# A change to a kernel

A Trainium2 kernel in Tile for eight cores. Each change is traced through the code before it is run; then its result is given, and at the end why.

## The inputs

From the reference program:

~~~python
kernel_name = 'mk_vit_tower_postln_d1_tok_img256_r4_409163'
~~~

The reference program's inputs, by name, type and shape, before any split over the cores:

~~~text
x: bfloat16 [8, 64, 128, 64]
L0_tok_W: bfloat16 [64, 1152]
L0_ffn_router_w: bfloat16 [8, 64]
L0_ffn_w1: bfloat16 [8, 64, 64]
L0_ffn_b1: bfloat16 [8, 64]
L0_ffn_w2: bfloat16 [8, 64, 64]
L0_ffn_b2: bfloat16 [8, 64]
~~~

## The kernel

This version passes the check below.

~~~python
import math
import numpy as np
import concourse.bass as bass
from concourse import mybir
F32 = mybir.dt.float32
BF = mybir.dt.bfloat16
AF = mybir.ActivationFunctionType
OP = mybir.AluOpType
AX = mybir.AxisListType
ALL = [list(range(8))]
C = 64
NT = 8
E = 8
OW = 65
VW = 66
NORM_FLOOR = 1e-24
LN_EPS = 1e-5
LN_SHIFT = 24
SYM = (1, 2, 3)
def input_shard_spec():
    return {"x": (("core_a", "core_b", "hbm"), None, None, None)}
def bc(ap, n):
    k = len(ap.shape)
    return ap.unsqueeze(k).to_broadcast([*ap.shape, n])
def dft_rows():
    import ml_dtypes
    p, f = np.arange(16), np.arange(9)
    ang = 2 * np.pi * np.outer(f, p) / 16
    d = np.concatenate([np.cos(ang), -np.sin(ang)]) / 4.0
    hi = d.astype(ml_dtypes.bfloat16)
    lo = (d - hi.astype(np.float64)).astype(ml_dtypes.bfloat16)
    rows = np.zeros((4, 32, 2, 16), ml_dtypes.bfloat16)
    rows[:, :18, 0], rows[:, :18, 1] = hi, lo
    return rows.reshape(128, 32)
def kernel(tc, ins, outs):
    nc = tc.nc
    x, W = ins["x"], ins["L0_tok_W"]
    rw, w1, b1, w2, b2 = (ins["L0_ffn_" + k] for k in ("router_w", "w1", "b1", "w2", "b2"))
    out = outs[0]
    dft = nc.inline_tensor(dft_rows(), name="dft_rows")
    pid = nc.partition_id()
    pool_pid = nc.gpsimd.partition_id()
    with (
        tc.tile_pool(name="const", bufs=1) as cp,
        tc.tile_pool(name="work", bufs=1) as wp,
        tc.tile_pool(name="e", bufs=6) as ep,
        tc.tile_pool(name="pss", bufs=2, space=bass.MemoryType.PSUM) as pss,
        tc.tile_pool(name="pso", bufs=1, space=bass.MemoryType.PSUM) as pso,
    ):
        nc.scalar.preload_act_table_set("natural_log_exp_and_others")
        wr = cp.tile([128, 16, C], BF, name="wr")
        wv = W[:, :].rearrange("(g d) (r c) -> g r d c", g=4, c=C)
        dsb = cp.tile([128, 2, 16], BF, name="dsb")
        nc.gpsimd.dma_start(out=dsb[:].rearrange("p a b -> p (a b)"), in_=dft[:, :])
        for g in range(4):
            (nc.sync if g % 2 == 0 else nc.scalar).dma_start(out=wr[32 * g : 32 * g + 18], in_=wv[g])
        xt = wp.tile([128, 72, C], BF, name="xt")
        for a, b in ((0, 24), (24, 48), (48, 72)):
            bb = min(b, 64)
            nc.sync.dma_start(out=xt[0:64, a:b, :], in_=x[0, :, a:b, :])
            nc.scalar.dma_start(out=xt[64:128, a:bb, :], in_=x[0, :, 64 + a : 64 + bb, :])
        w1d = cp.tile([128, E, C], BF, name="w1d")
        w1v = w1[:, :, :].rearrange("e d h -> d e h")
        w2p = cp.tile([128, 4, C], BF, name="w2p")
        b2s = cp.tile([8, C], BF, name="b2s")
        b1r = cp.tile([4, 128], BF, name="b1r")
        rwr = cp.tile([8, 2, C], BF, name="rwr")
        warm = cp.tile([128, 512], BF, name="warm")
        nc.vector.memset(warm[:], 0.0)
        eps = cp.tile([128, 1], F32, name="eps")
        nc.vector.memset(eps[:], LN_EPS * 2.0**LN_SHIFT)
        shift = cp.tile([128, 1], F32, name="shift")
        nc.vector.memset(shift[:], 0.5 * LN_SHIFT * math.log(2.0))
        vm = wp.tile([128, NT, VW], BF, name="vm")
        nc.vector.memset(vm[:, :, C : C + 1], 5.0)
        idt = cp.tile([128, 128], BF, name="idt")
        nc.gpsimd.memset(idt[:], 0.0)
        nc.gpsimd.affine_select(
            out=idt[:], in_=idt[:], compare_op=OP.not_equal, fill=1.0, base=0, pattern=[[-1, 128]], channel_multiplier=1
        )
        send = [wp.tile([128, 8, 4 * OW], BF, name=f"send{b}") for b in range(2)]
        for b in range(2):
            nc.gpsimd.memset(send[b][:], 0.0)
        nc.gpsimd.dma_start(out=w1d[0:64], in_=w1v)
        nc.gpsimd.dma_start(out=w1d[64:128], in_=w1v)
        nc.gpsimd.dma_start(out=w2p[:], in_=w2[:, :, :].rearrange("(k e) h d -> (e h) k d", e=2))
        nc.gpsimd.dma_start(out=b2s[:], in_=b2[:, :])
        nc.gpsimd.dma_start(out=b1r[:], in_=b1[:, :].rearrange("(k e) h -> k (e h)", e=2))
        nc.gpsimd.dma_start(out=rwr[:, 0, :], in_=rw[:, :])
        nc.gpsimd.dma_start(out=rwr[:, 1, :], in_=rw[:, :])
        res2 = cp.tile([128, C], BF, name="res2")
        nc.gpsimd.tensor_add(out=res2[:], in0=idt[:, 0:64], in1=idt[:, 64:128])
        nc.gpsimd.tensor_scalar(out=res2[:], in0=res2[:], scalar1=2.0, scalar2=1.0, op0=OP.mult, op1=OP.mult)
        sel = cp.tile([8, E, C], BF, name="sel")
        nc.gpsimd.tensor_copy(sel[:], bc(idt[0:8, 0:8], C))
        def rsqrt(dst, src, bias=0.0):
            nc.scalar.activation(dst, src, AF.Ln, scale=float(2**LN_SHIFT), bias=bias)
            nc.scalar.activation(dst, dst, AF.Exp, scale=-0.5, bias=shift[:])
        h = wp.tile([128, NT, C], F32, name="h")
        f = wp.tile([128, NT, C], F32, name="f")
        ss = wp.tile([128, NT], F32, name="ss")
        rn = wp.tile([128, NT], F32, name="rn")
        mx = wp.tile([128, NT], F32, name="mx")
        negm = wp.tile([128, NT], F32, name="negm")
        em = wp.tile([128, NT], F32, name="em")
        sq = wp.tile([128, NT, C], F32, name="sq")
        vp = wp.tile([128, NT, OW], BF, name="vp")
        ftd = wp.tile([128, NT, 128], BF, name="ftd")
        mine = wp.tile([128, 4, 128], BF, name="mine")
        def ks(ap, hf):
            return ap.rearrange("p (a k) d -> p a k d", a=2)[:, :, 2 * hf : 2 * hf + 2]
        def ks2(ap, hf):
            return ap.rearrange("p (a k) -> p a k", a=2)[:, :, 2 * hf : 2 * hf + 2]
        def keep_warm(n, tag="ro"):
            wps = pso.tile([128, 512], F32, name="wps", tag=tag)
            for _ in range(n):
                nc.tensor.matmul(wps[:], lhsT=warm[:, 0:128], rhs=warm[:], start=True, stop=True)
        weff = cp.tile([128, 16, C], BF, name="weff")
        xq = wp.tile([128, 8, 9, C], BF, name="xq")
        def fold():
            psw = [pss.tile([128, 2, 512], F32, name="psw", tag="s") for _ in range(2)]
            for d in range(16):
                for part in range(2):
                    for g in range(4):
                        rows = slice(32 * g, 32 * g + 18)
                        nc.tensor.matmul(
                            psw[g // 2][0:64, g % 2, d * 16 : d * 16 + 16],
                            lhsT=wr[rows, d, :],
                            rhs=dsb[rows, part, :],
                            start=(part == 0),
                            stop=(part == 1),
                        )
            for g2 in range(2):
                src = psw[g2][0:64, :, 0:256].rearrange("c g (d p) -> c p g d", p=16)
                for hf in range(2):
                    dst = weff[64 * hf : 64 * hf + 64, :, 32 * g2 : 32 * g2 + 32].rearrange(
                        "c p (g d) -> c p g d", g=2
                    )
                    if hf == 0 and g2 == 0:
                        nc.vector.tensor_copy(dst, src)
                    else:
                        nc.scalar.copy(dst, src)
        def regroup(m0, m1):
            if m1 == 9:
                nc.vector.tensor_copy(xt[64:128, 64:72, :], xt[64:128, 63:64, :].to_broadcast([64, 8, C]))
            nc.vector.tensor_copy(
                xq[:, :, m0:m1, :], xt[:, 8 * m0 : 8 * m1, :].rearrange("c (m q) v -> c q m v", q=8)
            )
        def embed(hf):
            psh = pss.tile([128, 2, 8, C], F32, name="psh", tag="s")
            for kk in range(2):
                for p in range(16):
                    for th in range(2):
                        rows = slice(th * 64, th * 64 + 64)
                        m0 = 2 * (2 * hf + kk) + p // 8
                        nc.tensor.matmul(
                            psh[:, th, kk, :],
                            lhsT=xq[rows, p % 8, m0 : m0 + 2, :].rearrange("c m v -> c (m v)"),
                            rhs=weff[rows, p, :],
                            start=(p == 0),
                            stop=(p == 15),
                        )
            return psh[:, :, 0:2, :]
        def square(hf, hp):
            nc.scalar.activation(ks(sq[:], hf), hp, AF.Square)
            nc.vector.reduce_sum(out=ks2(ss[:], hf), in_=ks(sq[:], hf), axis=AX.X)
            nc.vector.tensor_scalar_max(ks2(ss[:], hf), ks2(ss[:], hf), NORM_FLOOR)
            rsqrt(ks2(rn[:], hf), ks2(ss[:], hf))
        def normalize(hf, hp):
            nc.vector.tensor_mul(ks(vm[:, :, 0:C], hf), hp, bc(ks2(rn[:], hf), C))
            nc.scalar.copy(ks(h[:], hf), hp)
        def flip(hf):
            pst = pso.tile([128, 2, 2, 128], BF, name="pst", tag=("t", "y0")[hf])
            for th in range(2):
                for k in range(2):
                    for u in range(2):
                        nc.tensor.transpose(
                            pst[64 * u : 64 * u + 64, th, k, :], vm[:, 4 * th + 2 * hf + k, 0:C], idt[:]
                        )
            nc.vector.tensor_copy(
                ftd[:].rearrange("p (a k) d -> p a k d", a=2)[:, :, 2 * hf : 2 * hf + 2], pst[:]
            )
        fall = wp.tile([128, 8, 512], BF, name="fall")
        vall = wp.tile([128, 8, NT * VW], BF, name="vall")
        frel = [wp.tile([128, 4, 128], BF, name=f"frel{d}") for d in SYM]
        fswap = [wp.tile([128, 4, 128], BF, name=f"fswap{d}") for d in SYM]
        f4 = wp.tile([128, NT, 128], BF, name="f4")
        v4 = wp.tile([128, NT, VW], BF, name="v4")
        def pull(d, eng, me):
            slot = bass.ds((me + d) % 8, 1)
            eng.dma_start(
                out=frel[d - 1][:].rearrange("p q t -> p (q t)"), in_=fall[:, slot, :].rearrange("p r f -> p (r f)")
            )
        def pull_swapped(d):
            slot = bass.ds((pid + d) % 8, 1)
            for up in range(2):
                nc.sync.dma_start(
                    out=fswap[d - 1][64 * up : 64 * up + 64].rearrange("p q t -> p (q t)"),
                    in_=fall[64 - 64 * up : 128 - 64 * up, slot, :].rearrange("p r f -> p (r f)"),
                )
        negm4 = wp.tile([128, NT], F32, name="negm4")
        em4 = wp.tile([128, NT], F32, name="em4")
        vp4 = wp.tile([128, NT, OW], BF, name="vp4")
        oacc = wp.tile([128, NT, OW], F32, name="oacc")
        ysave = [wp.tile([128, 4, OW], F32, name=f"ysave{d}") for d in SYM]
        units, state = [], {}
        def unit(d, *blocks):
            units.append((d, blocks))
            return len(units) - 1
        own = [unit(0, (t, 0), (t, 1)) for t in range(NT)]
        wide = {d: [unit(d, (t, 0), (t, 1)) for t in range(4)] for d in SYM}
        tall = {(d, c): [unit(d, (t, c), (t + 1, c)) for t in (4, 6)] for d in SYM for c in range(2)}
        four = [[unit(4, (t, c), (t + 1, c)) for t in (0, 2, 4, 6)] for c in range(2)]
        def qk(n):
            d, blocks = units[n]
            sc = pss.tile([128, 1024], F32, name="sc", tag="s")
            for u, (t, c) in enumerate(blocks):
                rows = slice(64 * u, 64 * u + 64)
                if d in (0, 4):
                    mov = ftd[rows, 4 * c : 4 * c + 4, :]
                else:
                    mov = (frel if u == c else fswap)[d - 1][rows]
                nc.tensor.matmul(
                    sc[:, 512 * u : 512 * u + 512],
                    lhsT=(f4 if d == 4 else ftd)[rows, t, :],
                    rhs=mov.rearrange("p q t -> p (q t)"),
                    start=True,
                    stop=True,
                )
            e = ep.tile([128, NT, 128], BF, name="e")
            ef = e[:].rearrange("p c t -> p (c t)")
            bias = negm4 if d == 4 else negm
            if blocks[0][0] == blocks[1][0]:
                t = blocks[0][0]
                nc.scalar.activation(ef, sc[:], AF.Exp, bias=bias[:, t : t + 1])
            else:
                for u, (t, c) in enumerate(blocks):
                    cols = slice(512 * u, 512 * u + 512)
                    nc.scalar.activation(ef[:, cols], sc[:, cols], AF.Exp, bias=bias[:, t : t + 1])
            state[n] = [e, None]
        def sums(c, total):
            return [pso.tile([128, 4, OW], F32, name=f"y{c}", tag=f"y{c}"), 0, total]
        def columns(n, acc):
            d, blocks = units[n]
            e = state[n][0]
            for u, (t, c) in enumerate(blocks):
                y = acc[c]
                for o in range(4):
                    nc.tensor.matmul(
                        y[0][:, o, :],
                        lhsT=e[:, 4 * u + o, :],
                        rhs=(vp4 if d == 4 else vp)[:, t, :],
                        start=(y[1] == 0),
                        stop=(y[1] >= y[2] - 4),
                        skip_group_check=True,
                    )
                    y[1] += 1
        def turn(n):
            e = state[n][0]
            tp = pso.tile([128, NT, 128], BF, name="tp", tag="t")
            for c in range(NT):
                nc.tensor.transpose(tp[:, c, :], e[:, c, :], idt[:])
            et = ep.tile([128, NT, 128], BF, name="et")
            nc.vector.tensor_copy(et[:], tp[:])
            state[n][1] = et
        def rows_(n):
            d, blocks = units[n]
            et = state[n][1]
            one = blocks[0][0] == blocks[1][0]
            ro = pso.tile([128, 2, OW], F32, name="ro", tag="ro")
            for u, (t, c) in enumerate(blocks):
                for o in range(4):
                    k = 4 * c + o
                    nc.tensor.matmul(
                        ro[:, 0 if one else u, :],
                        lhsT=et[:, 4 * u + o, :],
                        rhs=vall[:, bass.ds((pid + d) % 8, 1), k * VW : k * VW + OW].rearrange("p r w -> p (r w)"),
                        start=(u == 0 and o == 0),
                        stop=(o == 3 and (u == 1 or not one)),
                        skip_group_check=True,
                    )
            for u in range(1 if one else 2):
                t = blocks[u][0]
                nc.vector.scalar_tensor_tensor(
                    out=oacc[:, t, :], in0=ro[:, u, :], scalar=em[:, t : t + 1], in1=oacc[:, t, :], op0=OP.mult, op1=OP.add
                )
        def slot(b, d):
            return send[b][:, bass.ds((pid + d) % 8, 1), :].rearrange("p r w -> p (r w)")
        def process(pair, acc, late, between=(), close=None, mid=None, early=False):
            a, b = pair
            turn(a)
            if late is not None:
                rows_(late)
            columns(a, acc)
            for n in between[:1]:
                qk(n)
            columns(b, acc)
            if mid is not None:
                mid()
            if early:
                close()
            turn(b)
            rows_(a)
            if close is not None and not early:
                close()
            for n in between[1:]:
                qk(n)
        b1t = cp.tile([128, 4], F32, name="b1t")
        rwt = cp.tile([128, 8], BF, name="rwt")
        got = [wp.tile([128, 8, 4 * OW], BF, name=f"got{b}") for b in range(2)]
        u = wp.tile([128, NT, C], F32, name="u")
        h1 = wp.tile([128, NT, C], F32, name="h1")
        hl = wp.tile([128, NT, 2, C], BF, name="hl")
        stat6 = wp.tile([128, NT, 6], F32, name="stat6")
        mv = wp.tile([128, NT, 2], F32, name="mv")
        rstd = wp.tile([128, NT], F32, name="rstd")
        ht = [wp.tile([128, 512], BF, name=f"ht{b}") for b in range(2)]
        g = [wp.tile([128, 4, 512], BF, name=f"g{b}") for b in range(2)]
        g2 = [wp.tile([128, 4, 512], BF, name=f"g2{b}") for b in range(2)]
        lg = wp.tile([128, NT, E], F32, name="lg")
        top = wp.tile([128, NT, 8], F32, name="top")
        pr = wp.tile([128, NT, E], F32, name="pr")
        den = wp.tile([128, NT, E], F32, name="den")
        keep = wp.tile([128, NT, E], F32, name="keep")
        tot = wp.tile([128, NT], F32, name="tot")
        two = wp.tile([128, NT], F32, name="two")
        comb = wp.tile([128, NT, E], BF, name="comb")
        ct = [wp.tile([8, 512], BF, name=f"ct{b}") for b in range(2)]
        cen = wp.tile([128, NT, C], F32, name="cen")
        zo = wp.tile([128, 2, 4 * C], BF, name="zo")
        full = [wp.tile([128, 8, 4 * C], BF, name=f"full{b}") for b in range(2)]
        half = [slice(0, 4), slice(4, 8)]
        def small_weights():
            pt = pso.tile([128, 1024], BF, name="pt", tag="ro")
            nc.tensor.transpose(pt[:, 0:4], b1r[:], idt[0:4, 0:4])
            nc.tensor.transpose(pt[:, 4:12], rwr[:].rearrange("e r d -> e (r d)"), idt[0:8, 0:8])
            nc.vector.tensor_copy(b1t[:], pt[:, 0:4])
            nc.vector.tensor_copy(rwt[:], pt[:, 4:12])
        def exchange(b):
            with tc.collective(replica_groups=ALL, shared_outs=[got[b][:]], sems=1) as cc:
                cc.remote_dma_broadcast_einops(
                    got[b][:], send[b][:], remote_sem=cc.sems[0], rearrange="R p S f -> S p R f"
                )
                cc.wait_inc(cc.sems[0], 16, acquire=[got[b][:]])
        def combine(b, y):
            for d in SYM:
                nc.tensor.matmul(
                    y[0][:].rearrange("p o w -> p (o w)"),
                    lhsT=idt[:],
                    rhs=got[b][:, bass.ds((pid + 8 - d) % 8, 1), :].rearrange("p r w -> p (r w)"),
                    start=False,
                    stop=(d == SYM[-1]),
                    skip_group_check=True,
                )
            nc.vector.tensor_add(out=oacc[:, half[b], :], in0=oacc[:, half[b], :], in1=y[0][:])
        def blend(b):
            s = half[b]
            nc.vector.tensor_mul(u[:, s], f[:, s], oacc[:, s, C : C + 1].to_broadcast([128, 4, C]))
            nc.vector.tensor_add(out=u[:, s], in0=u[:, s], in1=oacc[:, s, 0:C])
        def squares(b):
            for t in range(4 * b, 4 * b + 4):
                nc.scalar.activation(sq[:, t], u[:, t], AF.Square, accum_out=ss[:, t : t + 1])
        def floor(b):
            s = half[b]
            nc.vector.scalar_tensor_tensor(
                out=two[:, s], in0=oacc[:, s, C], scalar=NORM_FLOOR, in1=oacc[:, s, C], op0=OP.mult, op1=OP.mult
            )
            nc.vector.tensor_max(ss[:, s], ss[:, s], two[:, s])
        def stats(src, b):
            s = half[b]
            for t in range(4):
                nc.vector.bn_stats(out=stat6[:, 4 * b + t, :], in_=src[:, t, :])
            for t in range(4):
                nc.vector.bn_aggr(out=mv[:, 4 * b + t, :], in_=stat6[:, 4 * b + t, :])
        def residual(b):
            s = half[b]
            eng = nc.gpsimd if b == 0 else nc.vector
            eng.tensor_mul(u[:, s], u[:, s], bc(rn[:, s], C))
            eng.tensor_add(out=u[:, s], in0=u[:, s], in1=h[:, s])
        def center(src, b, eng=nc.vector):
            s = half[b]
            eng.tensor_sub(out=cen[:, s], in0=src, in1=mv[:, s, 0:1].to_broadcast([128, 4, C]))
        def scale_rows(b):
            s = half[b]
            eng = nc.gpsimd if b == 0 else nc.vector
            eng.tensor_mul(h1[:, s], cen[:, s], bc(rstd[:, s], C))
            eng.tensor_copy(hl[:, s, 0, :], h1[:, s])
            eng.tensor_sub(out=hl[:, s, 1, :], in0=h1[:, s], in1=hl[:, s, 0, :])
        def tokens(b):
            psx = pso.tile([128, 4, 128], BF, name="psx", tag="t")
            for t in range(4):
                nc.tensor.transpose(psx[:, t, :], hl[:, 4 * b + t].rearrange("p r d -> p (r d)"), idt[:])
            nc.vector.tensor_copy(
                ht[b][:].rearrange("p (t a v) -> p t a v", a=2, v=C),
                psx[:].rearrange("p t w -> p (t w)").rearrange("p (a t v) -> p t a v", a=2, v=C),
            )
        def route_in(b):
            s = half[b]
            psl = pso.tile([128, 4, E], F32, name="psl", tag="ro")
            for t in range(4):
                nc.tensor.matmul(
                    psl[:, t, :], lhsT=ht[b][:, t * 128 : t * 128 + 128], rhs=rwt[:], start=True, stop=True
                )
            nc.vector.tensor_copy(lg[:, s], psl[:])
            for t in range(4 * b, 4 * b + 4):
                nc.vector.max(out=top[:, t, :], in_=lg[:, t, :])
            nc.vector.tensor_sub(out=pr[:, s], in0=lg[:, s], in1=top[:, s, 0:1].to_broadcast([128, 4, E]))
            nc.vector.tensor_tensor(
                out=keep[:, s], in0=lg[:, s], in1=top[:, s, 1:2].to_broadcast([128, 4, E]), op=OP.is_ge
            )
        def route_exp(b):
            s = half[b]
            if b == 0:
                nc.scalar.activation(pr[:, s], pr[:, s], AF.Exp)
            else:
                nc.scalar.activation(pr[:, s], pr[:, s], AF.Tanh, scale=0.5)
        def route_out(b):
            s = half[b]
            if b == 1:
                nc.vector.tensor_scalar(
                    out=den[:, s], in0=pr[:, s], scalar1=-1.0, scalar2=1.0, op0=OP.mult, op1=OP.add
                )
                nc.vector.reciprocal(den[:, s], den[:, s])
                nc.vector.scalar_tensor_tensor(
                    out=pr[:, s], in0=pr[:, s], scalar=1.0, in1=den[:, s], op0=OP.add, op1=OP.mult
                )
            nc.vector.tensor_mul(keep[:, s], keep[:, s], pr[:, s])
            nc.vector.reduce_sum(out=tot[:, s], in_=pr[:, s], axis=AX.X)
            nc.vector.reduce_sum(out=two[:, s], in_=keep[:, s], axis=AX.X)
        def route_end(b):
            s = half[b]
            nc.vector.scalar_tensor_tensor(
                out=two[:, s], in0=tot[:, s], scalar=1e-12, in1=two[:, s], op0=OP.mult, op1=OP.max
            )
            nc.vector.reciprocal(two[:, s], two[:, s])
            nc.vector.tensor_mul(comb[:, s], keep[:, s], bc(two[:, s], E))
        def route_turn(b):
            psc = pso.tile([8, 4, 128], BF, name="psc", tag="t")
            for t in range(4):
                nc.tensor.transpose(psc[:, t, :], comb[:, 4 * b + t, :], idt[:])
            return psc
        def route_keep(b, psc):
            nc.vector.tensor_copy(ct[b][:], psc[:].rearrange("p t w -> p (t w)"))
        def hidden_in(b, kk):
            psg = pss.tile([128, 2, 512], F32, name="psg", tag="s")
            for i in range(2):
                k = 2 * kk + i
                nc.tensor.matmul(
                    psg[:, i, :],
                    lhsT=w1d[:, 2 * k : 2 * k + 2, :].rearrange("d e h -> d (e h)"),
                    rhs=ht[b][:],
                    start=True,
                    stop=True,
                )
            return psg
        def hidden_out(b, kk, psg, steps):
            for i in steps:
                k = 2 * kk + i
                nc.scalar.activation(g[b][:, k, :], psg[:, i, :], AF.Gelu, bias=b1t[:, k : k + 1])
        pb = [wp.tile([128, 4, 512], BF, name=f"pb{b}") for b in range(2)]
        def spread(b, kk, tags=None):
            if tags is None:
                psb = pss.tile([128, 2, 512], F32, name="psb", tag="s")
                dst = [psb[:, i, :] for i in range(2)]
            else:
                dst = [pso.tile([128, 512], F32, name="psb1", tag=tag)[:] for tag in tags]
            for i in range(2):
                k = 2 * kk + i
                nc.tensor.matmul(
                    dst[i],
                    lhsT=sel[:, 2 * k : 2 * k + 2, :].rearrange("d e h -> d (e h)"),
                    rhs=ct[b][:],
                    start=True,
                    stop=True,
                )
            return dst
        def keep_weights(b, kk, psb, i):
            nc.scalar.copy(pb[b][:, 2 * kk + i, :], psb[i])
        def weigh(b, k, eng, psb=None):
            src = pb[b][:, k, :] if psb is None else psb[k % 2]
            eng.tensor_mul(g2[b][:, k, :], g[b][:, k, :], src)
        def second(b, psy, steps):
            for n in steps:
                left, right = (
                    (g2[b][:, n], w2p[:, n, :]) if n < 4 else ((ht[b], res2[:]) if n == 4 else (ct[b], b2s[:]))
                )
                for t in range(4):
                    nc.tensor.matmul(
                        psy[:, t, :],
                        lhsT=left[:, t * 128 : t * 128 + 128],
                        rhs=right,
                        start=(n == 4 and t == 0),
                        stop=(n == steps[-1]),
                        skip_group_check=True,
                    )
        def final(b):
            nc.vector.tensor_mul(
                zo[:, b].rearrange("p (t d) -> p t d", d=C), cen[:, half[b]], bc(rstd[:, half[b]], C)
            )
        with tc.manual_schedule(
            engines={
                mybir.EngineType.PE,
                mybir.EngineType.Activation,
                mybir.EngineType.DVE,
                mybir.EngineType.Pool,
            }
        ):
            keep_warm(8)
            fold()
            regroup(0, 3)
            regroup(3, 6)
            keep_warm(4)
            hp0 = embed(0)
            regroup(6, 9)
            hp1 = embed(1)
            square(0, hp0)
            normalize(0, hp0)
            square(1, hp1)
            flip(0)
            keep_warm(4)
            normalize(1, hp1)
            nc.vector.tensor_mul(mx[:], ss[:], rn[:])
            nc.vector.scalar_tensor_tensor(
                out=negm[:], in0=mx[:], scalar=-1.0, in1=rn[:], op0=OP.mult, op1=OP.mult
            )
            nc.vector.tensor_copy(vm[:, :, C + 1 : C + 2], negm[:].unsqueeze(2))
            flip(1)
            keep_warm(2)
            nc.vector.tensor_copy(mine[0:64], ftd[0:64, 0:4, :])
            nc.vector.tensor_copy(mine[64:128], ftd[64:128, 4:8, :])
            nc.scalar.activation(em[:], negm[:], AF.Exp, scale=-1.0)
            nc.vector.tensor_mul(vp[:], vm[:, :, 0:OW], bc(em[:], OW))
            with tc.collective(replica_groups=ALL, shared_outs=[fall[:], vall[:]], sems=2) as cc:
                cc.remote_dma_broadcast_einops(
                    fall[:], mine[:].rearrange("p q t -> p (q t)"), remote_sem=cc.sems[0], repeat="R p f -> S p R f"
                )
                cc.wait_inc(cc.sems[0], 16, acquire=[fall[:]])
                pull(1, nc.gpsimd, pool_pid)
                cc.remote_dma_broadcast_einops(
                    vall[:], vm[:].rearrange("p t w -> p (t w)"), remote_sem=cc.sems[1], repeat="R p f -> S p R f"
                )
                cc.wait_inc(cc.sems[1], 16, acquire=[vall[:]])
            pull_swapped(1)
            pull(2, nc.sync, pid)
            pull_swapped(2)
            pull(3, nc.sync, pid)
            pull_swapped(3)
            slot4 = bass.ds((pid + 4) % 8, 1)
            nc.sync.dma_start(out=v4[:].rearrange("p t w -> p (t w)"), in_=vall[:, slot4, :].rearrange("p r f -> p (r f)"))
            for up in range(2):
                for th in range(2):
                    nc.sync.dma_start(
                        out=f4[64 * up : 64 * up + 64, 4 * th : 4 * th + 4, :].rearrange("p q t -> p (q t)"),
                        in_=fall[64 * th : 64 * th + 64, slot4, :].rearrange("p r f -> p (r f)"),
                    )
            acc = [sums(0, 32), sums(1, 32)]
            ahead = own + wide[1][:2]
            qk(ahead[0])
            qk(ahead[1])
            for n in range(8):
                columns(own[n], acc)
                qk(ahead[n + 2])
                if n < 6:
                    keep_warm(1)
                if n == 0:
                    nc.vector.tensor_mul(f[:], h[:], bc(rn[:], C))
                if n == 1:
                    nc.vector.tensor_scalar(out=f[:], in0=f[:], scalar1=0.8, scalar2=1.0, op0=OP.mult, op1=OP.mult)
            for b in range(2):
                nc.vector.tensor_copy(oacc[:, half[b], :], acc[b][0][:])
            def keep_second(d, acc):
                nc.vector.tensor_copy(ysave[d - 1][:], acc[1][0][:])
            def send_first(d, acc):
                nc.vector.tensor_copy(slot(0, d), acc[0][0][:].rearrange("p o w -> p (o w)"))
            def send_second(d, y):
                nc.vector.tensor_add(
                    out=slot(1, d),
                    in0=y[0][:].rearrange("p o w -> p (o w)"),
                    in1=ysave[d - 1][:].rearrange("p o w -> p (o w)"),
                )
            late = None
            for d in SYM:
                acc = [sums(0, 32), sums(1, 16)]
                if d > 1:
                    for n in wide[d][2:]:
                        qk(n)
                process(wide[d][:2], acc, late, between=wide[d][2:] if d == 1 else ())
                if d > 1:
                    for n in tall[d, 0]:
                        qk(n)
                process(
                    wide[d][2:],
                    acc,
                    wide[d][1],
                    between=tall[d, 0] if d == 1 else (),
                    close=lambda: keep_second(d, acc),
                )
                if d == 2:
                    small_weights()
                    nc.vector.tensor_copy(negm4[:], v4[:, :, C + 1])
                    nc.scalar.activation(em4[:], negm4[:], AF.Exp, scale=-1.0)
                    nc.vector.tensor_mul(vp4[:], v4[:, :, 0:OW], bc(em4[:], OW))
                if d < 3:
                    for n in wide[d + 1][:2]:
                        qk(n)
                    process(tall[d, 0], acc, wide[d][3], close=lambda: send_first(d, acc))
                else:
                    qk(four[0][0])
                    qk(four[0][1])
                    process(
                        tall[d, 0],
                        acc,
                        wide[d][3],
                        between=four[0][2:],
                        close=lambda: send_first(d, acc),
                        early=True,
                    )
                late = tall[d, 0][1]
            exchange(0)
            y = [sums(0, 64), None]
            columns(four[0][0], y)
            columns(four[0][1], y)
            qk(tall[1, 1][0])
            columns(four[0][2], y)
            keep_warm(1)
            qk(tall[1, 1][1])
            columns(four[0][3], y)
            combine(0, y[0])
            blend(0)
            y = sums(1, 16)
            qk(tall[2, 1][0])
            squares(0)
            qk(tall[2, 1][1])
            process(tall[1, 1], [None, y], late, close=lambda: send_second(1, y), mid=lambda: floor(0))
            rsqrt(rn[:, half[0]], ss[:, half[0]])
            residual(0)
            y = sums(0, 16)
            qk(tall[3, 1][0])
            qk(tall[3, 1][1])
            process(
                tall[2, 1],
                [None, y],
                tall[1, 1][1],
                close=lambda: send_second(2, y),
                mid=lambda: stats(u[:, half[0]], 0),
            )
            y = sums(1, 16)
            qk(four[1][0])
            rsqrt(rstd[:, half[0]], mv[:, half[0], 1], bias=eps[:])
            qk(four[1][1])
            center(u[:, half[0]], 0, nc.gpsimd)
            scale_rows(0)
            process(
                tall[3, 1],
                [None, y],
                tall[2, 1][1],
                between=four[1][2:],
                close=lambda: send_second(3, y),
                early=True,
            )
            exchange(1)
            rows_(tall[3, 1][1])
            y = sums(0, 64)
            columns(four[1][0], [None, y])
            columns(four[1][1], [None, y])
            tokens(0)
            columns(four[1][2], [None, y])
            columns(four[1][3], [None, y])
            route_in(0)
            route_exp(0)
            combine(1, y)
            route_out(0)
            blend(1)
            squares(1)
            route_end(0)
            keep_warm(4, "y1")
            psc = route_turn(0)
            floor(1)
            rsqrt(rn[:, half[1]], ss[:, half[1]])
            route_keep(0, psc)
            psb01 = spread(0, 1)
            psg01 = hidden_in(0, 1)
            psb00 = spread(0, 0, ("y0", "y1"))
            keep_weights(0, 1, psb01, 0)
            keep_weights(0, 1, psb01, 1)
            residual(1)
            stats(u[:, half[1]], 1)
            rsqrt(rstd[:, half[1]], mv[:, half[1], 1], bias=eps[:])
            psg00 = hidden_in(0, 0)
            center(u[:, half[1]], 1)
            scale_rows(1)
            hidden_out(0, 1, psg01, (0, 1))
            hidden_out(0, 0, psg00, (0,))
            weigh(0, 2, nc.gpsimd)
            weigh(0, 3, nc.gpsimd)
            tokens(1)
            route_in(1)
            route_exp(1)
            hidden_out(0, 0, psg00, (1,))
            psg10 = hidden_in(1, 0)
            psg11 = hidden_in(1, 1)
            hidden_out(1, 0, psg10, (0, 1))
            hidden_out(1, 1, psg11, (0, 1))
            nc.scalar.preload_act_table_set("natural_log_exp_and_others")
            route_out(1)
            route_end(1)
            psc = route_turn(1)
            weigh(0, 0, nc.vector, psb00)
            route_keep(1, psc)
            weigh(0, 1, nc.vector, psb00)
            psy = [pso.tile([128, 4, C], F32, name="psy", tag=("ro", "y0")[b]) for b in range(2)]
            second(0, psy[0], (4, 5))
            psb10 = spread(1, 0)
            psb11 = spread(1, 1)
            second(0, psy[0], (2, 3, 0, 1))
            second(1, psy[1], (4, 5))
            keep_weights(1, 1, psb11, 0)
            keep_weights(1, 1, psb11, 1)
            weigh(1, 0, nc.vector, psb10)
            stats(psy[0][:], 0)
            rsqrt(rstd[:, half[0]], mv[:, half[0], 1], bias=eps[:])
            weigh(1, 1, nc.vector, psb10)
            center(psy[0][:], 0)
            final(0)
            weigh(1, 2, nc.vector)
            weigh(1, 3, nc.vector)
            second(1, psy[1], (0, 1, 2, 3))
            stats(psy[1][:], 1)
            rsqrt(rstd[:, half[1]], mv[:, half[1], 1], bias=eps[:])
            center(psy[1][:], 1)
            final(1)
        with tc.collective(replica_groups=ALL, shared_outs=[full[0][:], full[1][:]], sems=2) as cc:
            for b in range(2):
                cc.remote_dma_broadcast_einops(full[b][:], zo[:, b], remote_sem=cc.sems[b], repeat="R p f -> S p R f")
            for b in range(2):
                cc.wait_inc(cc.sems[b], 16, acquire=[full[b][:]])
        ov = out[:, :, :].rearrange("b (v h a t) d -> h a v b (t d)", v=64, h=2, a=2)
        for b in range(2):
            for a in range(2):
                eng = nc.sync if a == 0 else nc.scalar
                eng.dma_start(out=ov[b, a], in_=full[b][a * 64 : a * 64 + 64])
~~~

## The check

Each version is built for the chip and then run in the instruction-level simulator with its race detector on. The run must end, and the outputs must be finite and agree with the reference within bounds. A version can fail by a data race, a semaphore race, a deadlock, NaN or inf, wrong values, a read of memory that it has not written, or a refusal by the build. The simulator fills memory that was never written with NaN and refuses most reads of bytes that still belong to an earlier tile. Tile gives a tile its slot at its first write; tiles of one tag take their slots in the order in which the code first writes them, while other ready work may be reordered; a deadlock over slots is found when the kernel is built.

## Change 1, to the kernel above

~~~diff
--- before.py
+++ after.py
@@ -2,6 +2,8 @@
 import numpy as np
 import concourse.bass as bass
 from concourse import mybir
+from concourse.libnrt import PhysicalAddress
+from concourse.replica_groups import get_dma_mask_from_physical, logical_to_physical_core_id
 F32 = mybir.dt.float32
 BF = mybir.dt.bfloat16
 AF = mybir.ActivationFunctionType
@@ -32,6 +34,12 @@
     rows = np.zeros((4, 32, 2, 16), ml_dtypes.bfloat16)
     rows[:, :18, 0], rows[:, :18, 1] = hi, lo
     return rows.reshape(128, 32)
+def route(arm, rank, sender=None):
+    chip = arm.logical - arm.logical % 8
+    src = arm.pa.phys if sender is None else logical_to_physical_core_id(chip + sender)
+    dst = logical_to_physical_core_id(chip + rank)
+    pa = PhysicalAddress.from_phys(dst)
+    return {"pid": pa.pnc, "routing_id": pa.rid}, get_dma_mask_from_physical(src, dst)
 def kernel(tc, ins, outs):
     nc = tc.nc
     x, W = ins["x"], ins["L0_tok_W"]
@@ -553,6 +561,8 @@
                         out=f4[64 * up : 64 * up + 64, 4 * th : 4 * th + 4, :].rearrange("p q t -> p (q t)"),
                         in_=fall[64 * th : 64 * th + 64, slot4, :].rearrange("p r f -> p (r f)"),
                     )
+            for b in range(2):
+                nc.gpsimd.memset(full[b][:], 0.0)
             acc = [sums(0, 32), sums(1, 32)]
             ahead = own + wide[1][:2]
             qk(ahead[0])
@@ -730,10 +740,15 @@
             center(psy[1][:], 1)
             final(1)
         with tc.collective(replica_groups=ALL, shared_outs=[full[0][:], full[1][:]], sems=2) as cc:
-            for b in range(2):
-                cc.remote_dma_broadcast_einops(full[b][:], zo[:, b], remote_sem=cc.sems[b], repeat="R p f -> S p R f")
-            for b in range(2):
-                cc.wait_inc(cc.sems[b], 16, acquire=[full[b][:]])
+            for arm in tc.SwitchCoreId([mybir.EngineType.Pool], n=128):
+                me = arm.logical % 8
+                dst, mask = route(arm, 0)
+                total = sum(bin(route(arm, 0, r)[1]).count("1") for r in range(8))
+                for b in range(2):
+                    cc.remote_dma(full[b][:, me, :], zo[:, b], remote_sem=cc.sems[b], dma_engine_mask=mask, **dst)
+                if me == 0:
+                    for b in range(2):
+                        cc.wait_inc(cc.sems[b], total, acquire=[full[b][:]])
         ov = out[:, :, :].rearrange("b (v h a t) d -> h a v b (t d)", v=64, h=2, a=2)
         for b in range(2):
             for a in range(2):
~~~

### Trace

1. The diff, in order.
- Imports: `PhysicalAddress`, `get_dma_mask_from_physical` and `logical_to_physical_core_id` are added. No buffer is touched.
- `route(arm, rank, sender=None)`: builds `pid`, `routing_id` and an engine mask for a destination in the chip's group of eight.
- Two `nc.gpsimd.memset(full[b][:], 0.0)`, inside the manual schedule before the `own` units. They touch `full0` and `full1`, [128, 8, 256] bf16.
- The last collective: two broadcasts and two waits of 16 become, per arm of `tc.SwitchCoreId`, two `cc.remote_dma` sends to rank 0. The waits of `total` sit under `if me == 0`. Touched: `zo`, `full`, `cc.sems[0..1]`.
- The output DMAs are unchanged and run on every core.

2. Memsets: legality and space. Both are Pool writes to SBUF, and GpSimd is barred only from PSUM. One `full` tile is 8 × 256 × 2 = 4096 bytes per partition. Both tiles already had their own names in the `work` pool with `bufs=1`, so no new tile appears. The first write moves earlier, which adds lifetime but no tag. `full` shares no tag with another tile.

3. Memsets: neighbours on Pool. Before them on Pool comes `pull(1, nc.gpsimd, pool_pid)`, inside the fall/vall collective; the next Pool compute after them is `residual(0)` with `eng = nc.gpsimd`. Neither touches `full`. The Trainium skill warns that consecutive Pool instructions are not a barrier between Q7 cores: a later one that reads partitions another core wrote can read stale bytes. No later Pool compute instruction reads `full`, so the hazard has no reader.

4. Could a remote write land in core 0's `full` before core 0's memset? The memset stands before `own` is processed, and the sends take `zo`, written by `final(0)` and `final(1)`. Sender 5 can reach `final` only after `exchange(1)`, whose wait of 16 needs core 0's send for that round. That send's data comes from `send_second(3, y)` on core 0, which is DVE work and does not by itself prove that Pool on core 0 is past the memset. However, `scale_rows(0)` and `center(..., nc.gpsimd)` run on core 0's Pool after the memset in program order. The tile is also named in `shared_outs=[full[0][:], full[1][:]]`, and a collective has ready signals that its peers wait for; the memset is a traced write to that tile. How the signal is attached is in unprinted lines, but the printed declaration is the ordering edge.

5. Sends, run by hand.
- Core 0: `me = 0`, sends `zo[:, 0]` (128 × 256) to slot `full[0][:, 0, :]` on rank 0, then b = 1.
- Core 3: `me = 3`, `full[0][:, 3, :]` and `full[1][:, 3, :]` on rank 0.
- Core 7: `me = 7`, slot 7 of each.

Shapes match: 128 × 256 each side. The eight slots are disjoint, 512 bytes each, covering 4096. On core 0 all slots are overwritten, the same layout as the old `"R p f -> S p R f"` with the sender as the slot.

6. Semaphore count. The old wait was 16 for eight senders, two each. The new one is `sum(bin(route(arm, 0, r)[1]).count("1") for r in range(8))`. For each r, `route` computes the mask from `chip + r` to rank 0. The sender's own mask is `route(arm, 0)`, with `src = arm.pa.phys`. These are the same pair of cores if `arm.pa.phys` equals the physical id of `arm.logical`. The total then adds one count per engine of each sender. `sems[0]` takes only b = 0 and `sems[1]` only b = 1. So a wait is met only when all eight transfers have arrived. Whether each engine adds exactly one is in the unprinted `remote_dma`; the code's own accounting is consistent.

7. Deadlock? On cores 1 to 7 there is no wait, so nothing can block there. Core 0 waits for eight senders, all of which send unconditionally. The arms are chosen by core id, and every core of a chip finds an arm. No cycle.

8. Waits that went away. Seven cores lost both `cc.wait_inc(..., acquire=[full[b][:]])`. Does their later read race? No core sends to cores 1 to 7: `dst` is always `route(arm, 0)`. Their `full` is therefore written only by the local memset, which the output DMA reads through traced dependencies. There is no race and no NaN, since the memset supplies zeros.

9. What do those cores store? `eng.dma_start(out=ov[b, a], in_=full[b][a * 64 : a * 64 + 64])` lies outside any `me` test and runs on all eight.
- Core 0: b, a = 0, 0 through 1, 1 store gathered values, the complete output.
- Core 3: the same four DMAs store 0.0 into every element of its `out`.
- Core 7: likewise zeros.

Before the change every core wrote the whole result, because the broadcast filled `full` everywhere. The code declares only `input_shard_spec`; nothing printed says that `out` is taken from rank 0 alone. If `out` is a tensor per core, seven of eight copies are zero. If it were one tensor, zeros and results would be stored to the same bytes with nothing ordering them. A normalised token output is not near zero, so the difference is gross.

10. The other new operands: `zo[:, b]` on the sending side and the mask keywords are plain; legality of `remote_dma` with these keywords is not decided by printed lines.

11. Weighing. Transport, count and ordering look sound on core 0. The certain effect is that cores 1 to 7 write zeros as their output, finite and wrong. The doubt is whether the comparison looks at those copies, which unseen lines decide. If it reads core 0 only, the version passes, and the riskiest access is the memset against the remote writes, closed by `shared_outs`. With outputs required to agree, finite wrong values are the likelier forecast.

Verdict before the run: it gives wrong values (chance of passing: 42 in 100).

### Result

The version passed the check.

## Why change 1 passed

A near version read memory that it had not written, or went out of bounds:

~~~text
concourse.bass_interp.WorkerFailure: Worker process crashed during simulation: 5 (exit code 1), 7 (exit code 1)
Worker 5 raised RuntimeError: Attempt to read data for sbuf tensor full0_225 (id: 81) accessed memory that's uninitialized
(The other workers' errors are in this exception's `raised`, and on stderr.)
~~~

From that version to this one:

~~~diff
--- before.py
+++ after.py
@@ -35,8 +35,10 @@
     rows[:, :18, 0], rows[:, :18, 1] = hi, lo
     return rows.reshape(128, 32)
-def route(arm, rank):
-    dst = logical_to_physical_core_id(arm.logical - arm.logical % 8 + rank)
+def route(arm, rank, sender=None):
+    chip = arm.logical - arm.logical % 8
+    src = arm.pa.phys if sender is None else logical_to_physical_core_id(chip + sender)
+    dst = logical_to_physical_core_id(chip + rank)
     pa = PhysicalAddress.from_phys(dst)
-    return {"pid": pa.pnc, "routing_id": pa.rid}, get_dma_mask_from_physical(arm.pa.phys, dst)
+    return {"pid": pa.pnc, "routing_id": pa.rid}, get_dma_mask_from_physical(src, dst)
 def kernel(tc, ins, outs):
     nc = tc.nc
@@ -560,4 +562,6 @@
                         in_=fall[64 * th : 64 * th + 64, slot4, :].rearrange("p r f -> p (r f)"),
                     )
+            for b in range(2):
+                nc.gpsimd.memset(full[b][:], 0.0)
             acc = [sums(0, 32), sums(1, 32)]
             ahead = own + wide[1][:2]
@@ -740,9 +744,10 @@
                 me = arm.logical % 8
                 dst, mask = route(arm, 0)
+                total = sum(bin(route(arm, 0, r)[1]).count("1") for r in range(8))
                 for b in range(2):
                     cc.remote_dma(full[b][:, me, :], zo[:, b], remote_sem=cc.sems[b], dma_engine_mask=mask, **dst)
                 if me == 0:
                     for b in range(2):
-                        cc.wait_inc(cc.sems[b], 8 * bin(mask).count("1"), acquire=[full[b][:]])
+                        cc.wait_inc(cc.sems[b], total, acquire=[full[b][:]])
         ov = out[:, :, :].rearrange("b (v h a t) d -> h a v b (t d)", v=64, h=2, a=2)
         for b in range(2):
~~~

The easiest place to break is on cores 1 to 7. After the change every send goes to rank 0 (`dst, mask = route(arm, 0)`), so nothing remote fills `full` there. Yet `eng.dma_start(out=ov[b, a], in_=full[b][a * 64 : a * 64 + 64])` still runs on every core. `nc.gpsimd.memset(full[b][:], 0.0)` gives those reads defined bytes, ordered by Tile's dependency on the tile.

The near version lacks that loop, and its workers 5 and 7 crashed; worker 5's message is a read of `full0_225` that is "uninitialized". The message does not name the instruction, but the output DMAs are the only lines that read `full`. The other lines that differ change the count, `total` for `8 * bin(mask).count("1")`, and a count writes no byte of `full` on worker 5's core. The rule is the checker's: a plain DMA's read of unwritten SBUF memory, as here, fails. In the unchanged kernel the `repeat="R p f -> S p R f"` broadcast filled `full` on all cores.

On core 0 the eight slots `full[b][:, me, :]`, 256 elements each, cover the tile. The output DMAs follow the join, so they wait for the largest total over the arms; on the other cores the join pads the count, so they do not hang.

The pass also shows that zeros stored by cores 1 to 7 are not held against the result. Likely only rank 0's copy is compared; no printed line says which.

On a chip. No chip run of this version is shown, and a pass in the simulator leaves that open.

The trace in hindsight. Step 9 traced the zeros correctly, but step 11 turned them into a forecast of wrong values: "With outputs required to agree, finite wrong values are the likelier forecast." That assumed all eight copies are compared, without a printed line for it. The design pointed the other way: `if me == 0` around the only wait, sends to rank 0 alone, and a memset useful only for making the other cores' reads defined.

Step 7 reached the right end by a false reason. "Core 0 waits" is wrong, since `wait_inc` here executes nothing; later accesses of `full` wait. "On cores 1 to 7 there is no wait" is also wrong: after the join their output DMAs wait for the largest total, and the join's padding lets them go.

Step 4 closed the memset against remote writes on the `shared_outs` declaration, whose ready signal is not printed, and the Pool lines it names, `scale_rows(0)` and `center`, feed nothing that core 0 sends in `exchange(1)`. It missed the printed chain: under the manual schedule DVE runs `mid=lambda: stats(u[:, half[0]], 0)` before `send_second(3, y)`, and those statistics read what `residual(0)` writes on Pool after the memset. A peer's `final` comes after its `blend(1)`, which needs that send. Step 8's heading, "Waits that went away", repeats step 7's slip: the calls went from seven arms, but the wait after the join stayed. Step 8 did find the real risk and the line that closes it.

To carry over. When a broadcast is replaced by sends to one rank, check that every other core's remaining reads of the receive buffer have a local writer, and do not count the unused copies as wrong values unless something printed says they are compared.
